# A change to a kernel

A Trainium2 kernel in raw Bass for eight cores. Each change is traced through the code before it is run; then its result is given, and at the end why.

## The inputs

From the reference program:

~~~python
kernel_name = 'mk_prb_d1_jaxref_4096_2be50a'
def setup_inputs(seed: int = 0):
    np.random.seed(seed)
    _w = jnp.asarray
    def _L0_attn_setup():
        import jax, jax.numpy as jnp
        import numpy as np
        IN_FEATURES = 4096
        OUT_FEATURES = 4096
        WEIGHT_SPARSITY = 0.9
        key = jax.random.key(seed)
        kx, kw, km, kb = jax.random.split(key, 4)
        x = jax.random.normal(kx, (4, 2048, IN_FEATURES), dtype=jnp.float32)
        dense_w = jax.random.normal(kw, (OUT_FEATURES, IN_FEATURES), dtype=jnp.float32)
        mask = jax.random.uniform(km, (OUT_FEATURES, IN_FEATURES)) >= WEIGHT_SPARSITY
        weight = dense_w * mask.astype(jnp.float32)
        bias = jax.random.uniform(kb, (OUT_FEATURES,), dtype=jnp.float32)
        return {'x': x, 'weight': weight, 'bias': bias}
    _L0_attn_in = _L0_attn_setup()
    def _L0_ffn_setup():
        import jax, jax.numpy as jnp
        import numpy as np
        B, S, D, I = (4, 2048, 4096, 11008)
        def _dequant_matmul(x, w_int8, scale):
            w = w_int8.astype(x.dtype)
            return jnp.einsum('bsd,od->bso', x, w) * scale
        key = jax.random.key(seed)
        ks = jax.random.split(key, 7)
        x = jax.random.normal(ks[0], (B, S, D), dtype=jnp.float32)
        gate_w = jax.random.randint(ks[1], (I, D), -127, 128, dtype=jnp.int32)
        up_w = jax.random.randint(ks[2], (I, D), -127, 128, dtype=jnp.int32)
        down_w = jax.random.randint(ks[3], (D, I), -127, 128, dtype=jnp.int32)
        gate_s = jax.random.uniform(ks[4], (1,), dtype=jnp.float32) * 0.01 + 0.001
        up_s = jax.random.uniform(ks[5], (1,), dtype=jnp.float32) * 0.01 + 0.001
        down_s = jax.random.uniform(ks[6], (1,), dtype=jnp.float32) * 0.01 + 0.001
        return {'x': x, 'gate_w': gate_w, 'gate_s': gate_s, 'up_w': up_w, 'up_s': up_s, 'down_w': down_w, 'down_s': down_s}
    _L0_ffn_in = _L0_ffn_setup()
    _d = {
        "L0_attn_x": _L0_attn_in["x"],
        "L0_attn_weight": _L0_attn_in["weight"],
        "L0_attn_bias": _L0_attn_in["bias"],
        "L0_ffn_gate_w": _L0_ffn_in["gate_w"],
        "L0_ffn_gate_s": _L0_ffn_in["gate_s"],
        "L0_ffn_up_w": _L0_ffn_in["up_w"],
        "L0_ffn_up_s": _L0_ffn_in["up_s"],
        "L0_ffn_down_w": _L0_ffn_in["down_w"],
        "L0_ffn_down_s": _L0_ffn_in["down_s"],
    }
    _x0 = _d["L0_attn_x"]
    _d["L0_attn_x"] = jax.random.normal(jax.random.fold_in(jax.random.key(seed), 1), (4, 2048, 4096), dtype=_x0.dtype)
    del _x0
    return _d
~~~

## The kernel

This version passes the check below.

~~~python
import numpy as np
import concourse.bass as bass
import concourse.mybir as mybir
from concourse.bass_utils import run_bass_kernel_spmd
from contextlib import ExitStack
F32 = mybir.dt.float32
F16 = mybir.dt.float16
BF16 = mybir.dt.bfloat16
I32 = mybir.dt.int32
AF = mybir.ActivationFunctionType
ALU = mybir.AluOpType
NCORES = 8
NTOK = 1024
HT = 512
D = 4096
DI = 11008
KT = 32
KH = 16
JT = 86
JH = 43
DTP = 16
EPS = 1e-5
HSCALE = 2.0 ** -27
SGMIN = 1e-30
KC = [15, 14, 14]
KC0 = [0, 15, 29]
NGU = 2 * JH
U_DN = NGU + DTP
NU = U_DN + len(KC) * DTP
ORDER = ("P1", "P5", "P6", "P2", "P7", "P3", "P4")
FIRST = [(0, "P1"), (0, "P2"), (0, "P5"), (1, "P1"), (1, "P2"), (1, "P5"), (0, "P3"), (0, "P6"),
         (0, "P7"), (1, "P3"), (1, "P6"), (0, "P4"), (1, "P7"), (1, "P4")]
MM_ORDER = FIRST + [(u, p) for u in range(2, NU) for p in ORDER]
MM = {x: n + 1 for n, x in enumerate(MM_ORDER)}
SM = {(u, p): 4 * u + n + 1 for u in range(NU) for n, p in enumerate(("S1", "S3", "S2", "S4"))}
CP_FIRST = [(0, "z1"), (0, "y1"), (1, "z1"), (1, "y1"), (0, "z2"), (1, "z2")]
CP = {x: n + 1 for n, x in enumerate(
    CP_FIRST + [(u, p) for u in range(2, NGU) for p in ("z1", "y1", "z2")])}
AD_FIRST = [(0, "11"), (1, "11"), (0, "22"), (0, "12"), (1, "22"), (1, "12")]
AD = {x: n + 1 for n, x in enumerate(
    AD_FIRST + [(u, p) for u in range(2, NGU) for p in ("11", "22", "12")])}
SI = {(j, p): 4 * j + n + 1 for j in range(JH) for n, p in enumerate(("11", "22", "12", "21"))}
HB = {(j, p): 4 * j + n + 1 for j in range(JH) for n, p in enumerate(("11", "22", "12", "21"))}
EV = {(u, p): 7 * (u - NGU) + n + 1 for u in range(NGU, NU) for n, p in enumerate(ORDER)}
def kcount(u):
    return KH if u < U_DN else KC[(u - U_DN) // DTP]
def build_program():
    nc = bass.Bass("TRN2", target_bir_lowering=False)
    xf = nc.dram_tensor("xf", [D, NTOK], F32, kind="ExternalInput").ap()
    wt = nc.dram_tensor("wt", [KT, 128, KT, 128], F32, kind="ExternalInput").ap()
    gp = nc.dram_tensor("gp", [JT, 128, KT, 128], I32, kind="ExternalInput").ap()
    up = nc.dram_tensor("up", [JT, 128, KT, 128], I32, kind="ExternalInput").ap()
    dw = nc.dram_tensor("dw", [DTP, 2, 128, 2, JH, 128], I32, kind="ExternalInput").ap()
    bs = nc.dram_tensor("bs", [128, KT], F32, kind="ExternalInput").ap()
    scl = nc.dram_tensor("scl", [128, 3], F32, kind="ExternalInput").ap()
    yt = nc.dram_tensor("yt", [D, NTOK], F32, kind="ExternalOutput").ap()
    yac = nc.dram_tensor("yac", [D, NTOK], F32, kind="Internal").ap()
    hfd = nc.dram_tensor("hfd", [7, 128, JH * HT], F16, kind="Internal").ap()
    es = ExitStack()
    sb = lambda name, shape, dt: es.enter_context(nc.sbuf_tensor(name, shape, dt))
    sem = lambda name: es.enter_context(nc.semaphore(name))
    xform = sb("xform", [128, 7 * KH * HT], F16)
    wraw = sb("wraw", [128, 2 * 2 * KT * 128], F16)
    wsum = sb("wsum", [128, 3 * KH * 128], F16)
    sil = sb("sil", [128, 4 * HT], F32)
    zs = sb("zs", [128, 3 * HT], F32)
    hf = sb("hf", [128, 2 * 7 * HT], F16)
    acc = sb("acc", [128, 2 * 4 * HT], F32)
    mr = sb("mr", [128, 4 * HT], F16)
    bias_sb = sb("bias_sb", [128, KT], F32)
    scl_sb = sb("scl_sb", [128, 16], F32)
    ones = sb("ones", [128, 128], F16)
    eps_sb = sb("eps_sb", [128, 1], F32)
    bank = [es.enter_context(nc.psum_tensor("ps%d" % i, [128, HT], F32)) for i in range(8)]
    sqb = hf[:, :].bitcast(BF16)
    s_cst = sem("s_cst")
    s_x = [sem("s_x%d" % i) for i in range(16)]
    s_top = [sem("s_top0"), sem("s_top1")]
    s_bot = [sem("s_bot0"), sem("s_bot1")]
    s_hst = [sem("s_hst0"), sem("s_hst1")]
    s_hld = [sem("s_hld%d" % i) for i in range(7)]
    s_ald = [sem("s_ald0"), sem("s_ald1")]
    s_ast = [sem("s_ast0"), sem("s_ast1")]
    s_one = sem("s_one")
    s_sq = sem("s_sq")
    s_stat = sem("s_stat")
    s_row = sem("s_row")
    s_ln = sem("s_ln")
    s_r = sem("s_r")
    s_xc = sem("s_xc")
    s_xf = sem("s_xf")
    s_scl = sem("s_scl")
    s_mm = sem("s_mm")
    s_sum = sem("s_sum")
    s_cp = sem("s_cp")
    s_silu = sem("s_silu")
    s_add = sem("s_add")
    s_h = sem("s_h")
    s_form = sem("s_form")
    s_ev = sem("s_ev")
    def quad(u, t, h, n):
        o = (((u % 2) * 2 + t) * 2 + h) * KH * 128
        return wraw[:, o:o + n * 128]
    def quad_k(u, t, h, k):
        o = (((u % 2) * 2 + t) * 2 + h) * KH * 128 + k * 128
        return wraw[:, o:o + 128]
    def wsm(i, n):
        return wsum[:, i * KH * 128:i * KH * 128 + n * 128]
    def wsm_k(i, k):
        return wsum[:, (i * KH + k) * 128:(i * KH + k + 1) * 128]
    def xg(f, k0, n):
        return xform[:, (f * KH + k0) * HT:(f * KH + k0 + n) * HT]
    def zb(u):
        return bank[(u % 2) * 3][:, :]
    def yb(u):
        return bank[(u % 2) * 3 + 1][:, :]
    def wb(u):
        return bank[(u % 2) * 3 + 2][:, :]
    def silt(i):
        return sil[:, i * HT:(i + 1) * HT]
    def zst(u, i):
        return (acc if u % 2 else zs)[:, i * HT:(i + 1) * HT]
    F1, F2, F3, F4, F5, F6, F7 = range(7)
    XQ = [(F1, 0), (F2, 1), (F4, 0), (F3, 1)]
    with es, nc.Block() as blk:
        @blk.sync
        def _(sy):
            sy.dma_start(bias_sb[:, :], bs).then_inc(s_cst, 16)
            sy.dma_start(scl_sb[:, 0:3], scl).then_inc(s_cst, 16)
            for j in range(JH):
                sy.wait_ge(s_form, 4 * (j + 1))
                sl = (j % 2) * 7 * HT
                sy.dma_start(
                    hfd[:, :, j * HT:(j + 1) * HT].rearrange("f p n -> p f n"),
                    hf[:, sl:sl + 7 * HT].rearrange("p (f n) -> p f n", f=7),
                ).then_inc(s_hst[j % 2], 16)
            sy.wait_ge(s_hst[0], 16 * ((JH + 1) // 2))
            sy.wait_ge(s_hst[1], 16 * (JH // 2))
            for c in range(len(KC)):
                ul = U_DN + c * DTP - 1
                k0, kc = KC0[c], KC[c]
                for f, p in ((F1, "P1"), (F5, "P5"), (F6, "P6"), (F2, "P2"), (F7, "P7"), (F3, "P3"), (F4, "P4")):
                    sy.wait_ge(s_mm, MM[ul, p])
                    sy.dma_start(xg(f, 0, kc), hfd[f, :, k0 * HT:(k0 + kc) * HT]).then_inc(s_hld[f], 16)
        @blk.gpsimd
        def _(g):
            def x_load(qi, gq):
                f, kh = XQ[qi]
                th = qi // 2
                r0 = (kh * KH + gq * 4) * 128
                g.dma_start(
                    xg(f, gq * 4, 4).rearrange("p (k n) -> p k n", k=4),
                    xf[r0:r0 + 512, th * HT:(th + 1) * HT].rearrange("(k p) n -> p k n", p=128),
                ).then_inc(s_x[qi * 4 + gq], 16)
            def w_load(u, t):
                o = ((u % 2) * 2 + t) * KT * 128
                dst = wraw[:, o:o + KT * 128]
                if u < NGU:
                    src = (gp, up)[u % 2][u // 2 + JH * t].rearrange("p k m -> p (k m)")
                elif u < U_DN:
                    src = wt[u - NGU + DTP * t].rearrange("p k m -> p (k m)")
                else:
                    c, d = divmod(u - U_DN, DTP)
                    src = dw[d, t][:, :, KC0[c]:KC0[c] + KC[c], :].rearrange("p h k m -> p h (k m)")
                    dst = dst.rearrange("p (h q) -> p h q", h=2)[:, :, 0:KC[c] * 128]
                g.dma_start(dst, src).then_inc((s_top, s_bot)[t][u % 2], 16)
            for gq in range(4):
                x_load(0, gq)
                x_load(1, gq)
            w_load(0, 0)
            for gq in range(4):
                x_load(2, gq)
                x_load(3, gq)
            w_load(0, 1)
            w_load(1, 0)
            w_load(1, 1)
            for u in range(2, NU):
                g.wait_ge(s_mm, MM[u - 2, "P2"])
                g.wait_ge(s_sum, SM[u - 2, "S4"])
                w_load(u, 0)
                g.wait_ge(s_mm, MM[u - 2, "P4"])
                w_load(u, 1)
        @blk.tensor
        def _(t):
            t.wait_ge(s_one, 1)
            for n in range(16):
                th, gq, kh = n // 8, n % 8 // 2, n % 2
                f = XQ[2 * th + kh][0]
                bx, bq = (bank[6], bank[7]) if th == 0 else (bank[3], bank[4])
                t.wait_ge(s_x[(2 * th + kh) * 4 + gq], 16)
                for k in range(4):
                    t.matmul(bx[:, :], ones[:, :], xg(f, gq * 4 + k, 1),
                             start=(n % 8 == 0 and k == 0), stop=(n % 8 == 7 and k == 3))
                t.wait_ge(s_sq, n + 1)
                for k in range(4):
                    o = ((n % 2) * 4 + k) * HT
                    i = t.matmul(bq[:, :], ones[:, :], sqb[:, o:o + HT],
                                 start=(n % 8 == 0 and k == 0), stop=(n % 8 == 7 and k == 3))
                i.then_inc(s_stat, 1)
            for u, p in MM_ORDER:
                n = kcount(u)
                c = (u - U_DN) // DTP
                newx = u >= U_DN and (u - U_DN) % DTP == 0
                def product(out, lhs, f, start, g0=0):
                    for k in range(n):
                        if u == 0 and g0 > 0 and k % 8 == 0:
                            t.wait_ge(s_xf, g0 + k // 8)
                        i = t.matmul(out, lhs(k), xg(f, k, 1), start=(start and k == 0),
                                     stop=(k == n - 1), skip_group_check=True)
                    i.then_inc(s_mm, 1)
                if p == "P1":
                    if 2 <= u < NGU + 2:
                        t.wait_ge(s_add, AD[u - 2, "12"])
                        if u % 2 == 0:
                            t.wait_ge(s_silu, SI[u // 2 - 1, "21"])
                        else:
                            t.wait_ge(s_h, HB[u // 2 - 1, "21"])
                    if u >= NGU + 2:
                        t.wait_ge(s_ev, EV[u - 2, "P4"])
                    t.wait_ge(s_top[u % 2], 16 * (u // 2 + 1))
                    if newx:
                        t.wait_ge(s_hld[F1], 16 * (c + 1))
                    product(zb(u), lambda k: quad_k(u, 0, 0, k), F1, True, 1)
                if p == "P2":
                    if newx:
                        t.wait_ge(s_hld[F2], 16 * (c + 1))
                    product(wb(u), lambda k: quad_k(u, 0, 1, k), F2, True, 3)
                if p == "P5":
                    t.wait_ge(s_sum, SM[u, "S1"])
                    if newx:
                        t.wait_ge(s_hld[F5], 16 * (c + 1))
                    product(yb(u), lambda k: wsm_k(0, k), F5, True, 7)
                if p == "P6":
                    t.wait_ge(s_sum, SM[u, "S2"])
                    if u < NGU:
                        t.wait_ge(s_cp, CP[u, "z1"])
                    else:
                        t.wait_ge(s_ev, EV[u, "P1"])
                    if newx:
                        t.wait_ge(s_hld[F6], 16 * (c + 1))
                    product(zb(u), lambda k: wsm_k(1, k), F6, False, 13)
                if p == "P7":
                    if u < NGU:
                        t.wait_ge(s_cp, CP[u, "z2"])
                    else:
                        t.wait_ge(s_ev, EV[u, "P6"])
                    if newx:
                        t.wait_ge(s_hld[F7], 16 * (c + 1))
                    product(zb(u), lambda k: quad_k(u, 1, 0, k), F7, False)
                if p == "P3":
                    t.wait_ge(s_sum, SM[u, "S4"])
                    if u < NGU:
                        t.wait_ge(s_cp, CP[u, "y1"])
                    else:
                        t.wait_ge(s_ev, EV[u, "P5"])
                    if newx:
                        t.wait_ge(s_hld[F3], 16 * (c + 1))
                    product(yb(u), lambda k: wsm_k(2, k), F3, False, 9)
                if p == "P4":
                    if u < NGU:
                        t.wait_ge(s_add, AD[u, "22"])
                    else:
                        t.wait_ge(s_ev, EV[u, "P7"])
                    if newx:
                        t.wait_ge(s_hld[F4], 16 * (c + 1))
                    product(zb(u), lambda k: quad_k(u, 1, 1, k), F4, False, 15)
        @blk.vector
        def _(v):
            def sum1(u):
                n = kcount(u)
                v.wait_ge(s_bot[u % 2], 16 * (u // 2 + 1))
                if u > 0:
                    v.wait_ge(s_mm, MM[u - 1, "P5"])
                v.tensor_add(wsm(0, n), quad(u, 1, 0, n), quad(u, 1, 1, n)).then_inc(s_sum, 1)
            def sum3(u):
                n = kcount(u)
                v.wait_ge(s_top[u % 2], 16 * (u // 2 + 1))
                v.tensor_sub(quad(u, 1, 0, n), quad(u, 0, 0, n), quad(u, 1, 0, n)).then_inc(s_sum, 1)
            def sum2(u):
                n = kcount(u)
                v.wait_ge(s_sum, SM[u, "S1"])
                if u > 0:
                    v.wait_ge(s_mm, MM[u - 1, "P6"])
                v.tensor_sub(wsm(1, n), wsm(0, n), quad(u, 0, 0, n)).then_inc(s_sum, 1)
            def sum4(u):
                n = kcount(u)
                v.wait_ge(s_sum, SM[u, "S2"])
                if u > 0:
                    v.wait_ge(s_mm, MM[u - 1, "P3"])
                v.tensor_sub(wsm(2, n), quad(u, 0, 1, n), wsm(1, n)).then_inc(s_sum, 1)
            v.memset(eps_sb[:, :], EPS)
            v.memset(ones[:, :], 1.0).then_inc(s_one, 1)
            v.wait_ge(s_cst, 32)
            v.tensor_scalar_mul(scl_sb[:, 3:4], scl_sb[:, 0:1], -1.0).then_inc(s_scl, 1)
            v.tensor_mul(scl_sb[:, 8:9], scl_sb[:, 1:2], scl_sb[:, 2:3])
            v.wait_ge(s_scl, 1)
            v.tensor_max(scl_sb[:, 4:5], scl_sb[:, 0:1], scl_sb[:, 3:4]).then_inc(s_scl, 1)
            v.wait_ge(s_scl, 2)
            v.tensor_scalar_max(scl_sb[:, 5:6], scl_sb[:, 4:5], SGMIN).then_inc(s_scl, 1)
            v.wait_ge(s_scl, 3)
            v.reciprocal(scl_sb[:, 6:7], scl_sb[:, 5:6]).then_inc(s_scl, 1)
            v.tensor_mul(scl_sb[:, 9:10], scl_sb[:, 8:9], scl_sb[:, 5:6]).then_inc(s_scl, 1)
            v.wait_ge(s_scl, 5)
            v.tensor_scalar_mul(scl_sb[:, 7:8], scl_sb[:, 6:7], HSCALE).then_inc(s_scl, 1)
            v.tensor_scalar_mul(scl_sb[:, 10:11], scl_sb[:, 9:10], 1.0 / HSCALE).then_inc(s_scl, 1)
            cu = scl_sb[:, 7:8]
            fd = scl_sb[:, 10:11]
            def square(n):
                th, gq, kh = n // 8, n % 8 // 2, n % 2
                f = XQ[2 * th + kh][0]
                o = (n % 2) * 4 * HT
                v.wait_ge(s_x[(2 * th + kh) * 4 + gq], 16)
                if n >= 2:
                    v.wait_ge(s_stat, n - 1)
                v.tensor_mul(sqb[:, o:o + 4 * HT], xg(f, gq * 4, 4), xg(f, gq * 4, 4)).then_inc(s_sq, 1)
            def rows(th):
                bx, bq = (bank[6], bank[7]) if th == 0 else (bank[3], bank[4])
                v.wait_ge(s_stat, 8 * (th + 1))
                v.tensor_scalar_mul(silt(0), bx[:, :], 1.0 / D).then_inc(s_row, 1)
                v.wait_ge(s_row, 4 * th + 1)
                v.tensor_copy(mr[:, 2 * th * HT:(2 * th + 1) * HT], silt(0)).then_inc(s_row, 1)
                v.tensor_mul(silt(1), silt(0), silt(0)).then_inc(s_row, 1)
                v.wait_ge(s_row, 4 * th + 3)
                v.scalar_tensor_tensor(silt(2), bq[:, :], 1.0 / D, silt(1),
                                       ALU.mult, ALU.subtract).then_inc(s_row, 1)
            def center(th, f, k0):
                x3 = xg(f, k0, 8).rearrange("p (k n) -> p k n", k=8)
                m = mr[:, 2 * th * HT:(2 * th + 1) * HT].unsqueeze(1).broadcast_to([128, 8, HT])
                v.tensor_sub(x3, x3, m).then_inc(s_xc, 1)
            def spread(th, f, k0, nc_):
                x3 = xg(f, k0, 8).rearrange("p (k n) -> p k n", k=8)
                r = mr[:, (2 * th + 1) * HT:(2 * th + 2) * HT].unsqueeze(1).broadcast_to([128, 8, HT])
                v.wait_ge(s_r, th + 1)
                v.wait_ge(s_xc, nc_)
                v.tensor_mul(x3, x3, r).then_inc(s_xf, 1)
            def hfs(j, f):
                o = ((j % 2) * 7 + f) * HT
                return hf[:, o:o + HT]
            def add11(u):
                v.wait_ge(s_mm, MM[u, "P2"])
                v.wait_ge(s_cp, CP[u, "z1"])
                v.tensor_add(zst(u, 0) if u % 2 else silt(0), wb(u), zst(u, 0)).then_inc(s_add, 1)
            def add22(u):
                v.wait_ge(s_mm, MM[u, "P7"])
                v.wait_ge(s_cp, CP[u, "y1"])
                v.tensor_add(zst(u, 1) if u % 2 else silt(3), zb(u), zst(u, 1)).then_inc(s_add, 1)
            def add12(u):
                v.wait_ge(s_mm, MM[u, "P3"])
                v.wait_ge(s_cp, CP[u, "z2"])
                v.tensor_add(zst(u, 2) if u % 2 else silt(1), yb(u), zst(u, 2)).then_inc(s_add, 1)
            def hmul(j, b, f, up_block, gate_block):
                v.wait_ge(s_silu, SI[j, b])
                v.scalar_tensor_tensor(hfs(j, f), up_block, cu, gate_block, ALU.mult, ALU.mult).then_inc(s_h, 1)
            def h11(u):
                if u >= 4:
                    v.wait_ge(s_hst[u // 2 % 2], 16 * (u // 4))
                v.wait_ge(s_add, AD[u, "11"])
                hmul(u // 2, "11", F1, zst(u, 0), silt(0))
            for n in range(8):
                square(n)
            rows(0)
            center(0, F1, 0)
            center(0, F1, 8)
            square(8)
            spread(0, F1, 0, 1)
            square(9)
            spread(0, F1, 8, 2)
            square(10)
            center(0, F2, 0)
            square(11)
            center(0, F2, 8)
            square(12)
            spread(0, F2, 0, 3)
            square(13)
            square(14)
            square(15)
            rows(1)
            spread(0, F2, 8, 4)
            center(1, F4, 0)
            center(1, F4, 8)
            spread(1, F4, 0, 5)
            spread(1, F4, 8, 6)
            for i in range(2):
                v.wait_ge(s_xf, 5 + i)
                v.tensor_sub(xg(F5, 8 * i, 8), xg(F4, 8 * i, 8), xg(F1, 8 * i, 8)).then_inc(s_xf, 1)
            sum1(0)
            center(1, F3, 0)
            center(1, F3, 8)
            spread(1, F3, 0, 7)
            spread(1, F3, 8, 8)
            sum3(0)
            sum2(0)
            add11(0)
            sum4(0)
            for i in range(2):
                v.wait_ge(s_xf, 9 + i)
                v.tensor_sub(xg(F7, 8 * i, 8), xg(F3, 8 * i, 8), xg(F4, 8 * i, 8)).then_inc(s_xf, 1)
            sum1(1)
            for i in range(2):
                v.wait_ge(s_xf, 11 + i)
                v.tensor_add(xg(F6, 8 * i, 8), xg(F7, 8 * i, 8), xg(F1, 8 * i, 8)).then_inc(s_xf, 1)
            add11(1)
            for i in range(2):
                v.wait_ge(s_xf, 13 + i)
                v.tensor_sub(xg(F4, 8 * i, 8), xg(F2, 8 * i, 8), xg(F6, 8 * i, 8)).then_inc(s_xf, 1)
            v.wait_ge(s_scl, 7)
            h11(1)
            sum3(1)
            sum2(1)
            sum4(1)
            add22(0)
            add12(0)
            for u in range(1, NGU):
                j, isup = divmod(u, 2)
                if u > 1:
                    add11(u)
                    if isup:
                        h11(u)
                sum1(u + 1)
                sum3(u + 1)
                add22(u)
                if isup:
                    v.wait_ge(s_add, AD[u, "22"])
                    hmul(j, "22", F3, zst(u, 1), silt(3))
                sum2(u + 1)
                add12(u)
                if isup:
                    v.wait_ge(s_add, AD[u, "12"])
                    hmul(j, "12", F4, zst(u, 2), silt(1))
                sum4(u + 1)
                if isup:
                    v.wait_ge(s_mm, MM[u, "P4"])
                    hmul(j, "21", F2, zb(u), silt(2))
                    v.wait_ge(s_h, HB[j, "12"])
                    v.tensor_sub(hfs(j, F5), hfs(j, F4), hfs(j, F1)).then_inc(s_form, 1)
                    v.tensor_sub(hfs(j, F7), hfs(j, F3), hfs(j, F4)).then_inc(s_form, 1)
                    v.wait_ge(s_form, 4 * j + 2)
                    v.tensor_add(hfs(j, F6), hfs(j, F7), hfs(j, F1)).then_inc(s_form, 1)
                    v.wait_ge(s_form, 4 * j + 3)
                    v.wait_ge(s_h, HB[j, "21"])
                    v.tensor_sub(hfs(j, F4), hfs(j, F2), hfs(j, F6)).then_inc(s_form, 1)
            for u in range(NGU, NU):
                q = u - NGU
                d = q % DTP
                at = u < U_DN
                ac = lambda i: acc[:, ((q % 2) * 4 + i) * HT:((q % 2) * 4 + i + 1) * HT]
                op = ALU.add if at else ALU.mult
                top = bias_sb[:, d:d + 1] if at else fd
                bot = bias_sb[:, DTP + d:DTP + d + 1] if at else fd
                def second(i, ps):
                    if at:
                        v.tensor_add(ac(i), ps, ac(i)).then_inc(s_ev, 1)
                    else:
                        v.scalar_tensor_tensor(ac(i), ps, fd, ac(i), ALU.mult, ALU.add).then_inc(s_ev, 1)
                v.wait_ge(s_mm, MM[u, "P1"])
                v.wait_ge(s_ald[q % 2], 16 * (q // 2 + 1))
                v.scalar_tensor_tensor(ac(0), zb(u), top, ac(0), op, ALU.add).then_inc(s_ev, 1)
                v.wait_ge(s_mm, MM[u, "P5"])
                v.scalar_tensor_tensor(ac(3), yb(u), bot, ac(3), op, ALU.add).then_inc(s_ev, 1)
                v.wait_ge(s_mm, MM[u, "P6"])
                v.scalar_tensor_tensor(ac(1), zb(u), top, ac(1), op, ALU.add).then_inc(s_ev, 1)
                v.wait_ge(s_mm, MM[u, "P2"])
                v.wait_ge(s_ev, EV[u, "P1"])
                second(0, wb(u))
                if u + 1 < NU:
                    sum1(u + 1)
                    sum3(u + 1)
                v.wait_ge(s_mm, MM[u, "P7"])
                v.wait_ge(s_ev, EV[u, "P5"])
                second(3, zb(u))
                if u + 1 < NU:
                    sum2(u + 1)
                v.wait_ge(s_mm, MM[u, "P3"])
                v.wait_ge(s_ev, EV[u, "P6"])
                second(1, yb(u))
                if u + 1 < NU:
                    sum4(u + 1)
                v.wait_ge(s_mm, MM[u, "P4"])
                v.scalar_tensor_tensor(ac(2), zb(u), bot, ac(2), op, ALU.add).then_inc(s_ev, 1)
        @blk.scalar
        def _(s):
            for th in range(2):
                s.wait_ge(s_row, 4 * (th + 1))
                s.activation(silt(3), silt(2), AF.Ln, bias=eps_sb[:, :]).then_inc(s_ln, 1)
                s.wait_ge(s_ln, th + 1)
                s.activation(mr[:, (2 * th + 1) * HT:(2 * th + 2) * HT], silt(3),
                             AF.Exp, scale=-0.5).then_inc(s_r, 1)
            sg = scl_sb[:, 0:1]
            def copy_z1(u):
                s.wait_ge(s_mm, MM[u, "P1"])
                s.copy(zst(u, 0), zb(u)).then_inc(s_cp, 1)
            def copy_y1(u):
                s.wait_ge(s_mm, MM[u, "P5"])
                s.copy(zst(u, 1), yb(u)).then_inc(s_cp, 1)
            def copy_z2(u):
                s.wait_ge(s_mm, MM[u, "P6"])
                s.copy(zst(u, 2), zb(u)).then_inc(s_cp, 1)
            def silu_of(u, b, i):
                s.wait_ge(s_add, AD[u, b])
                s.activation(silt(i), silt(i), AF.Silu, scale=sg).then_inc(s_silu, 1)
            def silu21(u):
                s.wait_ge(s_mm, MM[u, "P4"])
                if u >= 2:
                    s.wait_ge(s_h, HB[u // 2 - 1, "21"])
                s.activation(silt(2), zb(u), AF.Silu, scale=sg).then_inc(s_silu, 1)
            copy_z1(0)
            copy_y1(0)
            copy_z1(1)
            silu_of(0, "11", 0)
            copy_y1(1)
            copy_z2(0)
            silu_of(0, "22", 3)
            silu_of(0, "12", 1)
            copy_z2(1)
            silu21(0)
            for u in range(2, NGU):
                copy_z1(u)
                copy_y1(u)
                copy_z2(u)
                if u % 2 == 0:
                    silu_of(u, "11", 0)
                    silu_of(u, "22", 3)
                    silu_of(u, "12", 1)
                    silu21(u)
            def a_load(q):
                c, d = divmod(q, DTP)
                src = (xf if c == 0 else yac).rearrange("(t d p) n -> d p t n", t=2, p=128)[d]
                o = (q % 2) * 4 * HT
                s.dma_start(acc[:, o:o + 4 * HT].rearrange("p (t n) -> p t n", t=2),
                            src).then_inc(s_ald[q % 2], 16)
            s.wait_ge(s_h, HB[JH - 1, "12"])
            a_load(0)
            a_load(1)
            for q in range(NU - NGU):
                c, d = divmod(q, DTP)
                dst = (yt if c == len(KC) else yac).rearrange("(t d p) n -> d p t n", t=2, p=128)[d]
                o = (q % 2) * 4 * HT
                s.wait_ge(s_ev, 7 * (q + 1))
                s.dma_start(dst, acc[:, o:o + 4 * HT].rearrange("p (t n) -> p t n", t=2)
                            ).then_inc(s_ast[q % 2], 16)
                if q + 2 < NU - NGU:
                    s.wait_ge(s_ast[q % 2], 16 * (q // 2 + 1))
                    a_load(q + 2)
            s.wait_ge(s_ast[0], 16 * ((NU - NGU) // 2))
            s.wait_ge(s_ast[1], 16 * ((NU - NGU) // 2))
    return nc
_NC_CACHE = {}
def _get_program():
    if "nc" not in _NC_CACHE:
        _NC_CACHE["nc"] = build_program()
    return _NC_CACHE["nc"]
def kernel(L0_attn_x, L0_attn_weight, L0_attn_bias, L0_ffn_gate_w, L0_ffn_gate_s,
           L0_ffn_up_w, L0_ffn_up_s, L0_ffn_down_w, L0_ffn_down_s):
    x = np.ascontiguousarray(np.asarray(L0_attn_x, dtype=np.float32).reshape(NCORES * NTOK, D))
    W = np.asarray(L0_attn_weight, dtype=np.float32)
    b = np.asarray(L0_attn_bias, dtype=np.float32)
    G = np.asarray(L0_ffn_gate_w, dtype=np.int32)
    U = np.asarray(L0_ffn_up_w, dtype=np.int32)
    Dw = np.asarray(L0_ffn_down_w, dtype=np.int32)
    wth = np.ascontiguousarray(W.reshape(KT, 128, KT, 128).transpose(0, 3, 2, 1))
    gph = np.ascontiguousarray(G.reshape(JT, 128, KT, 128).transpose(0, 3, 2, 1))
    uph = np.ascontiguousarray(U.reshape(JT, 128, KT, 128).transpose(0, 3, 2, 1))
    dwh = np.ascontiguousarray(
        Dw.reshape(2, DTP, 128, 2, JH, 128).transpose(1, 0, 5, 3, 4, 2))
    bsh = np.ascontiguousarray(b.reshape(KT, 128).T)
    sclh = np.ascontiguousarray(np.broadcast_to(np.stack(
        [np.asarray(L0_ffn_gate_s, np.float32).reshape(()),
         np.asarray(L0_ffn_up_s, np.float32).reshape(()),
         np.asarray(L0_ffn_down_s, np.float32).reshape(())]).reshape(1, 3), (128, 3)))
    nc = _get_program()
    in_maps = []
    for c in range(NCORES):
        xf_c = np.ascontiguousarray(x[c * NTOK:(c + 1) * NTOK, :].T)
        in_maps.append({"xf": xf_c, "wt": wth, "gp": gph, "up": uph,
                        "dw": dwh, "bs": bsh, "scl": sclh})
    res = run_bass_kernel_spmd(nc, in_maps, core_ids=list(range(NCORES)))
    out = np.empty((NCORES * NTOK, D), dtype=np.float32)
    for c in range(NCORES):
        out[c * NTOK:(c + 1) * NTOK, :] = res.results[c]["yt"].T
    return out.reshape(4, 2048, D)
~~~

## The check

Each version is built for the chip and then run in the instruction-level simulator with its race detector on. The run must end, and the outputs must be finite and agree with the reference within bounds. A version can fail by a data race, a semaphore race, a deadlock, NaN or inf, wrong values, a read of memory that it has not written, or a refusal by the build. The simulator fills memory that was never written with NaN and refuses most reads of bytes that still belong to an earlier tile. The race detector takes semaphore waits and drains, with what follows from them, as order. Queue order serves between TensorE's matmuls and transposes, except in the row-tile case below; on another engine it does not order a compute instruction's write after an earlier compute instruction's read, whatever the distance. It also counts as data races, when nothing orders them, two engines on one PSUM bank and 32-partition quadrant, reads included; two matmuls from different row tiles of one tiling mode into one bank and quadrant; and two Pool instructions in which different Q7 cores both read or both write the same 16 partitions, the cores being counted from each operand's start partition. A wait on an engine's compute instruction covers its earlier compute instructions. Most reads of SBUF or PSUM bytes last written under another tensor's name are refused, padding included.

## Change 1, to the kernel above

~~~diff
--- before.py
+++ after.py
@@ -27,6 +27,19 @@
 NGU = 2 * JH
 U_DN = NGU + DTP
 NU = U_DN + len(KC) * DTP
+NST = 1 + len(KC)
+def stage_row(st, i):
+    return i if st % 2 == 0 else DTP - 1 - i
+def stage_slot(st, i):
+    return (stage_row(st, i) + 1) % 2
+ALD = {}
+AST = {}
+for _st in range(NST):
+    for _i in range(DTP):
+        if _st == 0 or _i >= 2:
+            ALD[_st, _i] = 1 + sum(stage_slot(*z) == stage_slot(_st, _i) for z in ALD)
+        if _st == NST - 1 or _i < DTP - 2:
+            AST[_st, _i] = 1 + sum(stage_slot(*z) == stage_slot(_st, _i) for z in AST)
 ORDER = ("P1", "P5", "P6", "P2", "P7", "P3", "P4")
 FIRST = [(0, "P1"), (0, "P2"), (0, "P5"), (1, "P1"), (1, "P2"), (1, "P5"), (0, "P3"), (0, "P6"),
          (0, "P7"), (1, "P3"), (1, "P6"), (0, "P4"), (1, "P7"), (1, "P4")]
@@ -60,23 +73,23 @@
     sb = lambda name, shape, dt: es.enter_context(nc.sbuf_tensor(name, shape, dt))
     sem = lambda name: es.enter_context(nc.semaphore(name))
     xform = sb("xform", [128, 7 * KH * HT], F16)
-    wraw = sb("wraw", [128, 2 * 2 * KT * 128], F16)
+    wraw = sb("wraw", [128, 3 * 2 * KT * 128], F16)
     wsum = sb("wsum", [128, 3 * KH * 128], F16)
-    sil = sb("sil", [128, 4 * HT], F32)
-    zs = sb("zs", [128, 3 * HT], F32)
-    hf = sb("hf", [128, 2 * 7 * HT], F16)
-    acc = sb("acc", [128, 2 * 4 * HT], F32)
-    mr = sb("mr", [128, 4 * HT], F16)
+    ph = sb("ph", [128, 34 * HT], F16)
     bias_sb = sb("bias_sb", [128, KT], F32)
     scl_sb = sb("scl_sb", [128, 16], F32)
     ones = sb("ones", [128, 128], F16)
     eps_sb = sb("eps_sb", [128, 1], F32)
     bank = [es.enter_context(nc.psum_tensor("ps%d" % i, [128, HT], F32)) for i in range(8)]
-    sqb = hf[:, :].bitcast(BF16)
+    phw = ph[:, 0:20 * HT].bitcast(F32)
+    hf = ph[:, 20 * HT:34 * HT]
+    sqb = ph[:, 20 * HT:28 * HT].bitcast(BF16)
+    mr = ph[:, 30 * HT:34 * HT]
+    hspare = ph[:, 16 * HT:31 * HT]
     s_cst = sem("s_cst")
     s_x = [sem("s_x%d" % i) for i in range(16)]
-    s_top = [sem("s_top0"), sem("s_top1")]
-    s_bot = [sem("s_bot0"), sem("s_bot1")]
+    s_top = [sem("s_top%d" % i) for i in range(3)]
+    s_bot = [sem("s_bot%d" % i) for i in range(3)]
     s_hst = [sem("s_hst0"), sem("s_hst1")]
     s_hld = [sem("s_hld%d" % i) for i in range(7)]
     s_ald = [sem("s_ald0"), sem("s_ald1")]
@@ -99,10 +112,10 @@
     s_form = sem("s_form")
     s_ev = sem("s_ev")
     def quad(u, t, h, n):
-        o = (((u % 2) * 2 + t) * 2 + h) * KH * 128
+        o = (((u % 3) * 2 + t) * 2 + h) * KH * 128
         return wraw[:, o:o + n * 128]
     def quad_k(u, t, h, k):
-        o = (((u % 2) * 2 + t) * 2 + h) * KH * 128 + k * 128
+        o = (((u % 3) * 2 + t) * 2 + h) * KH * 128 + k * 128
         return wraw[:, o:o + 128]
     def wsm(i, n):
         return wsum[:, i * KH * 128:i * KH * 128 + n * 128]
@@ -110,6 +123,11 @@
         return wsum[:, (i * KH + k) * 128:(i * KH + k + 1) * 128]
     def xg(f, k0, n):
         return xform[:, (f * KH + k0) * HT:(f * KH + k0 + n) * HT]
+    def hg(c, i, k0, n):
+        p = (7 + 7 * c + i) % 8
+        if p == 7:
+            return hspare[:, k0 * HT:(k0 + n) * HT]
+        return xg(p, k0, n)
     def zb(u):
         return bank[(u % 2) * 3][:, :]
     def yb(u):
@@ -117,10 +135,13 @@
     def wb(u):
         return bank[(u % 2) * 3 + 2][:, :]
     def silt(i):
-        return sil[:, i * HT:(i + 1) * HT]
+        return phw[:, i * HT:(i + 1) * HT]
     def zst(u, i):
-        return (acc if u % 2 else zs)[:, i * HT:(i + 1) * HT]
-    F1, F2, F3, F4, F5, F6, F7 = range(7)
+        o = 4 + 3 * (u % 2) + i
+        return phw[:, o * HT:(o + 1) * HT]
+    def acs(sl, i, n):
+        return phw[:, (sl * 4 + i) * HT:(sl * 4 + i + n) * HT]
+    F1, F5, F6, F2, F7, F3, F4 = range(7)
     XQ = [(F1, 0), (F2, 1), (F4, 0), (F3, 1)]
     with es, nc.Block() as blk:
         @blk.sync
@@ -137,11 +158,13 @@
             sy.wait_ge(s_hst[0], 16 * ((JH + 1) // 2))
             sy.wait_ge(s_hst[1], 16 * (JH // 2))
             for c in range(len(KC)):
-                ul = U_DN + c * DTP - 1
                 k0, kc = KC0[c], KC[c]
-                for f, p in ((F1, "P1"), (F5, "P5"), (F6, "P6"), (F2, "P2"), (F7, "P7"), (F3, "P3"), (F4, "P4")):
-                    sy.wait_ge(s_mm, MM[ul, p])
-                    sy.dma_start(xg(f, 0, kc), hfd[f, :, k0 * HT:(k0 + kc) * HT]).then_inc(s_hld[f], 16)
+                for i in range(7):
+                    if i > 0:
+                        sy.wait_ge(s_mm, MM[U_DN + c * DTP - 1, ORDER[i - 1]])
+                    elif c > 0:
+                        sy.wait_ge(s_mm, MM[U_DN + (c - 1) * DTP - 1, "P4"])
+                    sy.dma_start(hg(c, i, 0, kc), hfd[i, :, k0 * HT:(k0 + kc) * HT]).then_inc(s_hld[i], 16)
         @blk.gpsimd
         def _(g):
             def x_load(qi, gq):
@@ -153,32 +176,35 @@
                     xf[r0:r0 + 512, th * HT:(th + 1) * HT].rearrange("(k p) n -> p k n", p=128),
                 ).then_inc(s_x[qi * 4 + gq], 16)
             def w_load(u, t):
-                o = ((u % 2) * 2 + t) * KT * 128
+                o = ((u % 3) * 2 + t) * KT * 128
                 dst = wraw[:, o:o + KT * 128]
                 if u < NGU:
                     src = (gp, up)[u % 2][u // 2 + JH * t].rearrange("p k m -> p (k m)")
                 elif u < U_DN:
                     src = wt[u - NGU + DTP * t].rearrange("p k m -> p (k m)")
                 else:
-                    c, d = divmod(u - U_DN, DTP)
+                    c, i = divmod(u - U_DN, DTP)
+                    d = stage_row(c + 1, i)
                     src = dw[d, t][:, :, KC0[c]:KC0[c] + KC[c], :].rearrange("p h k m -> p h (k m)")
                     dst = dst.rearrange("p (h q) -> p h q", h=2)[:, :, 0:KC[c] * 128]
-                g.dma_start(dst, src).then_inc((s_top, s_bot)[t][u % 2], 16)
+                g.dma_start(dst, src).then_inc((s_top, s_bot)[t][u % 3], 16)
             for gq in range(4):
                 x_load(0, gq)
                 x_load(1, gq)
-            w_load(0, 0)
             for gq in range(4):
                 x_load(2, gq)
                 x_load(3, gq)
+            w_load(0, 0)
             w_load(0, 1)
             w_load(1, 0)
             w_load(1, 1)
-            for u in range(2, NU):
-                g.wait_ge(s_mm, MM[u - 2, "P2"])
-                g.wait_ge(s_sum, SM[u - 2, "S4"])
+            w_load(2, 0)
+            w_load(2, 1)
+            for u in range(3, NU):
+                g.wait_ge(s_mm, MM[u - 3, "P2"])
+                g.wait_ge(s_sum, SM[u - 3, "S4"])
                 w_load(u, 0)
-                g.wait_ge(s_mm, MM[u - 2, "P4"])
+                g.wait_ge(s_mm, MM[u - 3, "P4"])
                 w_load(u, 1)
         @blk.tensor
         def _(t):
@@ -205,7 +231,8 @@
                     for k in range(n):
                         if u == 0 and g0 > 0 and k % 8 == 0:
                             t.wait_ge(s_xf, g0 + k // 8)
-                        i = t.matmul(out, lhs(k), xg(f, k, 1), start=(start and k == 0),
+                        rhs = xg(f, k, 1) if u < U_DN else hg(c, f, k, 1)
+                        i = t.matmul(out, lhs(k), rhs, start=(start and k == 0),
                                      stop=(k == n - 1), skip_group_check=True)
                     i.then_inc(s_mm, 1)
                 if p == "P1":
@@ -217,7 +244,7 @@
                             t.wait_ge(s_h, HB[u // 2 - 1, "21"])
                     if u >= NGU + 2:
                         t.wait_ge(s_ev, EV[u - 2, "P4"])
-                    t.wait_ge(s_top[u % 2], 16 * (u // 2 + 1))
+                    t.wait_ge(s_top[u % 3], 16 * (u // 3 + 1))
                     if newx:
                         t.wait_ge(s_hld[F1], 16 * (c + 1))
                     product(zb(u), lambda k: quad_k(u, 0, 0, k), F1, True, 1)
@@ -268,13 +295,13 @@
         def _(v):
             def sum1(u):
                 n = kcount(u)
-                v.wait_ge(s_bot[u % 2], 16 * (u // 2 + 1))
+                v.wait_ge(s_bot[u % 3], 16 * (u // 3 + 1))
                 if u > 0:
                     v.wait_ge(s_mm, MM[u - 1, "P5"])
                 v.tensor_add(wsm(0, n), quad(u, 1, 0, n), quad(u, 1, 1, n)).then_inc(s_sum, 1)
             def sum3(u):
                 n = kcount(u)
-                v.wait_ge(s_top[u % 2], 16 * (u // 2 + 1))
+                v.wait_ge(s_top[u % 3], 16 * (u // 3 + 1))
                 v.tensor_sub(quad(u, 1, 0, n), quad(u, 0, 0, n), quad(u, 1, 0, n)).then_inc(s_sum, 1)
             def sum2(u):
                 n = kcount(u)
@@ -440,10 +467,11 @@
                     v.wait_ge(s_h, HB[j, "21"])
                     v.tensor_sub(hfs(j, F4), hfs(j, F2), hfs(j, F6)).then_inc(s_form, 1)
             for u in range(NGU, NU):
-                q = u - NGU
-                d = q % DTP
+                st, n = divmod(u - NGU, DTP)
+                d = stage_row(st, n)
+                sl = stage_slot(st, n)
                 at = u < U_DN
-                ac = lambda i: acc[:, ((q % 2) * 4 + i) * HT:((q % 2) * 4 + i + 1) * HT]
+                ac = lambda i: acs(sl, i, 1)
                 op = ALU.add if at else ALU.mult
                 top = bias_sb[:, d:d + 1] if at else fd
                 bot = bias_sb[:, DTP + d:DTP + d + 1] if at else fd
@@ -453,7 +481,10 @@
                     else:
                         v.scalar_tensor_tensor(ac(i), ps, fd, ac(i), ALU.mult, ALU.add).then_inc(s_ev, 1)
                 v.wait_ge(s_mm, MM[u, "P1"])
-                v.wait_ge(s_ald[q % 2], 16 * (q // 2 + 1))
+                if (st, n) in ALD:
+                    v.wait_ge(s_ald[sl], 16 * ALD[st, n])
+                else:
+                    v.wait_ge(s_ev, EV[u - 1 - 2 * n, "P4"])
                 v.scalar_tensor_tensor(ac(0), zb(u), top, ac(0), op, ALU.add).then_inc(s_ev, 1)
                 v.wait_ge(s_mm, MM[u, "P5"])
                 v.scalar_tensor_tensor(ac(3), yb(u), bot, ac(3), op, ALU.add).then_inc(s_ev, 1)
@@ -522,27 +553,29 @@
                     silu_of(u, "22", 3)
                     silu_of(u, "12", 1)
                     silu21(u)
-            def a_load(q):
-                c, d = divmod(q, DTP)
-                src = (xf if c == 0 else yac).rearrange("(t d p) n -> d p t n", t=2, p=128)[d]
-                o = (q % 2) * 4 * HT
-                s.dma_start(acc[:, o:o + 4 * HT].rearrange("p (t n) -> p t n", t=2),
-                            src).then_inc(s_ald[q % 2], 16)
-            s.wait_ge(s_h, HB[JH - 1, "12"])
-            a_load(0)
-            a_load(1)
-            for q in range(NU - NGU):
-                c, d = divmod(q, DTP)
-                dst = (yt if c == len(KC) else yac).rearrange("(t d p) n -> d p t n", t=2, p=128)[d]
-                o = (q % 2) * 4 * HT
-                s.wait_ge(s_ev, 7 * (q + 1))
-                s.dma_start(dst, acc[:, o:o + 4 * HT].rearrange("p (t n) -> p t n", t=2)
-                            ).then_inc(s_ast[q % 2], 16)
-                if q + 2 < NU - NGU:
-                    s.wait_ge(s_ast[q % 2], 16 * (q // 2 + 1))
-                    a_load(q + 2)
-            s.wait_ge(s_ast[0], 16 * ((NU - NGU) // 2))
-            s.wait_ge(s_ast[1], 16 * ((NU - NGU) // 2))
+            def a_load(st, i):
+                sl = stage_slot(st, i)
+                src = (xf if st == 0 else yac).rearrange("(t d p) n -> d p t n", t=2, p=128)[stage_row(st, i)]
+                s.dma_start(acs(sl, 0, 4).rearrange("p (t n) -> p t n", t=2), src).then_inc(s_ald[sl], 16)
+            def a_store(st, i):
+                sl = stage_slot(st, i)
+                dst = (yt if st == NST - 1 else yac).rearrange("(t d p) n -> d p t n", t=2, p=128)[stage_row(st, i)]
+                s.dma_start(dst, acs(sl, 0, 4).rearrange("p (t n) -> p t n", t=2)).then_inc(s_ast[sl], 16)
+            s.wait_ge(s_add, AD[NGU - 2, "12"])
+            s.wait_ge(s_h, HB[JH - 1, "11"])
+            a_load(0, 0)
+            s.wait_ge(s_h, HB[JH - 1, "21"])
+            a_load(0, 1)
+            for st in range(NST):
+                for i in range(DTP):
+                    if (st, i) in AST:
+                        s.wait_ge(s_ev, EV[NGU + st * DTP + i, "P4"])
+                        a_store(st, i)
+                        if i + 2 < DTP:
+                            s.wait_ge(s_ast[stage_slot(st, i)], 16 * AST[st, i])
+                            a_load(st, i + 2)
+            s.wait_ge(s_ast[0], 16 * max(AST[z] for z in AST if stage_slot(*z) == 0))
+            s.wait_ge(s_ast[1], 16 * max(AST[z] for z in AST if stage_slot(*z) == 1))
     return nc
 _NC_CACHE = {}
 def _get_program():
~~~

### Trace

1. Hunks in order.
- Constants: adds `NST`, `stage_row`, `stage_slot`, `ALD`, `AST`.
- Memory: `wraw` gets three weight slots; `sil`, `zs`, `hf`, `acc`, `mr` become views of one `ph`; adds `hspare`; `s_top`/`s_bot` go to three each.
- Helpers: `quad` and `quad_k` use `u % 3`; new `hg`, `acs`; `silt` and `zst` move into `phw`; the factors are renumbered in `ORDER` order.
- Sync: the hidden-factor loads go to `hg(c, i)` with new waits.
- Pool: weights are prefetched three deep; `dw` rows follow `stage_row`.
- TensorE: the moving operand is `hg` from `U_DN` on; `s_top` index changes.
- VectorE: `s_bot`/`s_top` indices; accumulator slot and its wait.
- ScalarE: `a_load`/`a_store` skip transfers at stage borders.

2. Space per partition: `xform` 114688, `wraw` 49152, `wsum` 12288, `ph` 34816, small ones 128+64+256+4, total 211396. The Trainium skill's SBUF page gives about 208 KiB usable. It fits with about 1,400 bytes over.

3. Do the views in `ph` collide? In units of HT fp16: `silt` 0-8, even `zst` 8-14, odd `zst` 14-20, `hf` 20-34, `sqb` 20-28, `mr` 30-34, `acs` slot 0 at 0-8, slot 1 at 8-16, `hspare` 16-31. During the norm, `sqb` and `mr` are disjoint. `mr` is overwritten by j=1 in `hf` (27-34); its last reader, the eighth `spread`, is the tenth `s_xf` increment, and `v.wait_ge(s_xf, 9 + i)` reaches 10 before that. `h11(1)` writes 20-21 after `rows(1)` waited `s_stat` 16, so the squares have been consumed.

4. First accumulator loads. `a_load(0, 0)` has slot 1, 8-16: even `zst` and `zst(171, 0)`. It waits `AD[170, "12"]` and `HB[42, "11"]`, the last readers of both. `a_load(0, 1)` has slot 0, the four `silt`; `HB[42, "21"]` is the last of their readers. Closed.

5. Stage borders. Stage 0: i=14 is row 14 slot 1, i=15 row 15 slot 0. Stage 1: i=0 is row 15 slot 0, i=1 row 14 slot 1. Stage 1 ends with i=14 row 1 slot 0, i=15 row 0 slot 1; stage 2 starts with row 0 slot 1. `EV[u - 1 - 2 * n, "P4"]` gives the previous unit for n=0 and three back for n=1, i=14 of the stage before. The kept data match. Stage 1 i=2 reloads row 13 of `yac`, stored at (0, 13) and waited, because 13+2 < 16. `dw` and the output row both use `stage_row(c + 1, i)`. Each `s_ald` load follows an `EV` whose unit had consumed that slot's previous load; each repeated `s_ast` store follows a wait on the previous one. These counts hold.

6. Weight slots. `w_load(u, 0)` waits `MM[u - 3, "P2"]` and `SM[u - 3, "S4"]`; the first needed `s_top[u % 3]` at 16·((u-3)//3+1), so only one load is in flight on that semaphore. `w_load(u, 1)` waits `MM[u - 3, "P4"]`, after the sums that read the bottom half. For u=3 this is unit 0, slot 0.

7. Are the bytes under `hg` free when loaded? `p = (7 + 7c + i) % 8`: c=0 gives 7,0,1,2,3,4,5; c=1 gives 6,7,0,1,2,3,4; c=2 gives 5,6,7,0,1,2,3. For c=0 i=0, `hspare` holds 15 HT, exactly `KC[0]`; `s_form` 172 and both `s_hst` waits end all readers, `zst(171, 1)` and `zst(171, 2)` included. For c=0 i=1, place 0 held F1, waited at `MM[187, "P1"]`. For c=1 i=0, place 6 held attention's F4, waited at `MM[187, "P4"]`. For c=1 i=1, place 7 was c=0's F1, waited at `MM[203, "P1"]`. For c=2 i=0, place 5 was c=0's F4, waited at `MM[203, "P4"]`. No data is overwritten early, and the `hfd` index equals the new factor number.

8. Does the same hold for the counts of `s_hld`? All loads of factor i increment `s_hld[i]`, without regard to place. The consumer is `t.wait_ge(s_hld[F1], 16 * (c + 1))` in P1 of the first unit of each chunk, unit 188 for c=0. The second load on `s_hld[0]`, c=1 i=0, is issued after `sy.wait_ge(s_mm, MM[U_DN + (c - 1) * DTP - 1, "P4"])`, which is unit 187's P4. That product comes before unit 188's P1 in `MM_ORDER`, hence before TensorE's wait for 16.

9. Does anything else order the first load's completion before the second's issue? Sync never waits on `s_hld`. Its waits for c=0 i=1..6 are on unit 187's P1 to P3, none of which consumed `hg(0, 0)`. The two DMAs share the sync queue, but the skill's DMA page says completion is not FIFO per issuing engine, that two DMAs in flight on one semaphore can satisfy a wait before the earlier has landed, and asks for a semaphore per in-flight slot. So `s_hld[0] >= 16` at unit 188 can be met by increments of either load.

10. The previous version waited `MM[ul, "P1"]` with `ul` the last unit of the preceding chunk, whose chunk had already waited on `s_hld[F1]`; that order went with the removed line. The same gap recurs at c=2: issued after unit 203's P4, while the wait for 32 is at unit 204's P1. For i > 0 the load waits on unit 203 (c=1) or 219 (c=2), which lies inside the chunk that consumed the earlier load; those are sound.

11. Timing: the first load starts about sixteen units earlier, so in the simulator it will likely have landed, and values would come out right. The fault is one of semaphore order, which the detector judges without timing. No deadlock was found: each sync wait names an earlier product than the one needing the load.

12. Weighing: addresses, rows, slots and space hold. The one open place is `s_hld[0]`, with two loads outstanding before the wait for the first; it is present on every schedule as a missing order. The forecast is a semaphore race, with residual doubt only over whether the detector takes same-queue DMA increments as ordered.

Verdict before the run: it fails with a semaphore race (chance of passing: 12 in 100).

### Result

The version failed with a semaphore race.

~~~text
SemaphoreRace: SP (I-150) increments semaphore 125:s_hld0 from 16 to 32 and is not ordered after PE (I-13539)'s wait for it >= 16, which can be met by SP (I-136) (incremented it to 16) and also by this update: on hardware the wait may pass after either.
~~~

## Trying a fix

Steps 8 to 10 found it: SP I-150, the c=1 load, raises `s_hld0` from 16 to 32 unordered against PE I-13539's wait for 16, meant for SP I-136. A sync wait for `16 * c` before each reissue supplies the order, at c=2 too, and keeps the early load.

~~~diff
--- before.py
+++ after.py
@@ -165,4 +165,5 @@
                     elif c > 0:
                         sy.wait_ge(s_mm, MM[U_DN + (c - 1) * DTP - 1, "P4"])
+                        sy.wait_ge(s_hld[0], 16 * c)
                     sy.dma_start(hg(c, i, 0, kc), hfd[i, :, k0 * HT:(k0 + kc) * HT]).then_inc(s_hld[i], 16)
         @blk.gpsimd
~~~

The increments to 32 and 48 now follow the increments that TensorE's waits for 16 and 32 count, which makes them safe even before those waits. The new waits need only loads already issued, whose own waits name earlier products, so no cycle arises. No bytes or counts change. The remaining risk is a second fault hidden by the first, in the accumulator slots or the `ph` views; a recount of both found none. Chance of passing: 90 in 100.

The patched version passed the check.

The pass confirms that the semaphore order was the reported fault, and no second one showed; the patched version was not run on a chip. The patch cures it and keeps the change whole, giving up only two factor-0 loads in flight together. A separate semaphore per chunk for factor 0 would also serve. The forecast's "whose own waits name earlier products" is false for c=0: its first load follows `s_form` and `s_hst` waits.

## Why change 1 failed

An increment outside a wait's count is safe when it is ordered after that wait or after the increments that the wait counted. The detector's message reports the missing order after the wait, and the Trainium skill's DMA page warns against two DMAs in flight on one semaphore. Before the change, the wait on P1 of the last unit before each chunk supplied the first kind of order. A chip has the same hole, though the first load has some sixteen units' head start, so stale data there is unlikely (not run).

The trace in hindsight. The trace's forecast was right. Steps 8 and 9 decided it: the second load is gated by the P4 of the last attention unit, 101, and in the failing version nothing on the sync engine waits for `s_hld`. The unit numbers from 170 to 219 in steps 4, 7, 8, 9 and 10 are false, each 86 too high: `NGU = 2 * JH` is 86, `U_DN` is 102 and `NU` is 150, so 170 stands for 84, 171 for 85, 187 for 101, 188 for 102, 203 for 117, 204 for 118 and 219 for 133. The `s_form` count of 172 in step 7 is right, and the argument does not turn on the numbers. Step 11's distance is right: between the two loads' waits lie the sixteen attention units 86 to 101. The failing result settles step 12's doubt: the detector does not take the increments of these two loads on one queue as ordered. Step 11's "each sync wait names an earlier product" is false in one place: the waits on `s_form` and `s_hst` before the first load name no product. They still make no cycle, for neither needs a hidden-factor load.

To carry over. When a DMA load is moved ahead of the last product of the preceding stage, check that it is still issued behind the consumer's wait for the previous load on the same semaphore, or behind a wait for that load's full count, not only that its bytes are free.
